# A change to a kernel

A Trainium2 kernel in raw Bass. Each change is traced through the code before it is run; then its result is given, and at the end why.

## The inputs

From the reference program:

~~~python
kernel_name = 'mk_flamingo_gated_d1_seqx_r4_1c35ac'
~~~

The reference program's inputs, by name, type and shape:

~~~text
x: float32 [32, 128, 512]
ctx_2048: float32 [32, 128, 512]
g_xattn: float32 [1]
g_ffn: float32 [1]
L0_xattn_Wq: float32 [512, 128]
L0_xattn_Wkv: float32 [1024, 128]
L0_xattn_Wout: float32 [128, 512]
L0_xattn_bout: float32 [128]
L0_ffn_w_gate: float32 [2048, 512]
L0_ffn_w_up: float32 [2048, 512]
L0_ffn_w_down: float32 [512, 2048]
~~~

## The kernel

This version passes the check below. Parts that the changes do not touch are left out, as marked.

~~~python
import concourse.bass as bass
from concourse import mybir
from contextlib import ExitStack
F32 = mybir.dt.float32
F16 = mybir.dt.float16
BF16 = mybir.dt.bfloat16
F8 = mybir.dt.float8e4
ALU = mybir.AluOpType
ACT = mybir.ActivationFunctionType
AX = mybir.AxisListType
def gated_cross_attention_and_bitlinear_ffn(
    nc, x, ctx, g_xattn, g_ffn, WqT, WkvT, WoutT, bout, w_gateT, w_upT, w_downT, hadamard, eye, y
):
    B, C, N = x.shape
    HID = WqT.shape[1]
    D = 64
    H = HID // D
    NP = H // 2
    NT = N // 128
    FF = w_gateT.shape[1]
    FC = FF // 128
    FS = FF // 512
    LN_EPS = 1e-5
    Q_EPS = 1e-5
    MAGIC = 1536.0
    EXP_SHIFT = 8.0
    cm = ExitStack()
    with cm:
        def sb(name, shape, dt):
            return cm.enter_context(nc.sbuf_tensor(name, shape, dt))
        def pb(name, shape, dt):
            return cm.enter_context(nc.psum_tensor(name, shape, dt))
        def sem(name):
            return cm.enter_context(nc.semaphore(name))
        eye32 = sb("eye32", [128, 128], F32)
        eye16 = sb("eye16", [128, 128], F16)
# ... lines 37 to 68 left out
        neg_max = sb("neg_max", [128, H, NT], F16)
        max_row = sb("max_row", [4 * NT, 2, 128], F16)
# ... lines 71 to 74 left out
        P = sb("P", [128, 2, 2 * N], F32)
        P_hl = sb("P_hl", [128, 2, 2, NT, N], F16)
        rsum = sb("rsum", [128, NT], F32)
        O = sb("O", [128, NT, HID], F32)
        OT = sb("OT", [128, 2, NP, N], F16)
# ... lines 80 to 86 left out
        xq = sb("xq", [128, N], F16)
        xqT = sb("xqT", [128, NT, 128], BF16)
        cs = sb("cs", [128, 8 + FS], F32)
        th = sb("th", [128, 2, 512], F32)
        hb = sb("hb", [128, 2, FF], F32)
        hT = sb("hT", [128, 2, FF], F16)
        hq = hb[:, 0, 0:FF // 2].bitcast(F16)
        hqT = hT[:, 0, :].bitcast(BF16).rearrange("p (a t) -> p a t", a=FC)
        yo = z[:, 1, :]
        A_BANKS, S_BANKS = 2, 2
        psA = pb("psA", [128, A_BANKS, 512], F32)
        psS = pb("psS", [128, S_BANKS, 512], F32)
        psO = pb("psO", [128, 2, 512], F32)
        psC = pb("psC", [128, 2, 512], F32)
        consts_in, attn_w_in = sem("consts_in"), sem("attn_w_in")
        had_copied = sem("had_copied")
        attn_w_split = sem("attn_w_split")
        raw_in = [sem("raw_in_0"), sem("raw_in_1"), sem("raw_in_2")]
        raw_summed, raw_rounded, abs_done = sem("raw_summed"), sem("raw_rounded"), sem("abs_done")
        w_chain = sem("w_chain")
        w_rowsum, w_sum = sem("w_rowsum"), sem("w_sum")
        ones_done, tb_done, tanh_done, w_ready, half_done = sem("ones_done"), sem("tb_done"), sem("tanh_done"), sem("w_ready"), sem("half_done")
        x_in, ctx_in, out_done = sem("x_in"), sem("ctx_in"), sem("out_done")
        a_chain = sem("a_chain")
        a_var, a_rstd = sem("a_var"), sem("a_rstd")
        a_hi, a_lo = sem("a_hi"), sem("a_lo")
        a_filled = sem("a_filled")
        a_split_hi = sem("a_split_hi")
        a_free = sem("a_free")
        heads_in, max_in = [sem("heads_in_0"), sem("heads_in_1")], [sem("max_in_0"), sem("max_in_1")]
        s_filled = sem("s_filled")
        p_done = sem("p_done")
        p_hi, p_lo = sem("p_hi"), sem("p_lo")
        p_used = sem("p_used")
        o_filled = sem("o_filled")
        o_rsum = sem("o_rsum")
        o_hi = sem("o_hi")
        o_free = sem("o_free")
# ... lines 125 to 139 left out
        A_ORDER = [("q", 0), ("k", 0)]
        for p in range(NP):
            between = {1: [("v", p)], 3: [("q", p + 1)], 5: [("k", p + 1)]} if p < NP - 1 else {1: [("v", p)]}
            for i in range(2 * NT):
                A_ORDER += [("max", 2 * NT * p + i)] + between.get(i, [])
            if p == NP // 2:
                A_ORDER.insert(len(A_ORDER) - 7, ("row", 0))
        A_ORDER += [("row", 1)]
        A_USES = len(A_ORDER)
        S_USES = H * NT
        HALF = H * NT // 2
        O_ORDER = []
        for h in range(H):
            O_ORDER.append(("pv", h))
            if h % 2 == 0 and h:
                O_ORDER.append(("oT", h // 2 - 1))
        O_USES = len(O_ORDER)
        C_ORDER = [("oT", NP - 1), ("out", 0), ("zT", 0), ("had", 0), ("xqT", 0)]
        for s in range(FS):
# ... lines 159 to 163 left out
        C_USES = len(C_ORDER)
        SCALAR_FREES = ("had", "had2")
        C_FREES_A = sum(name in SCALAR_FREES for name, _ in C_ORDER)
        C_FREES_V = C_USES - C_FREES_A - 1
        A_CHAIN, C_CHAIN = 2, 13
        FLY = 4
        def at(eng, s, per, n, k):
            v = n * per + k
            if isinstance(v, int):
                if v > 0:
                    eng.wait_ge(s, v)
                return
            eng.wait_ge(s, v)
        def before(u, uses, banks=2):
            return (0, u - banks) if u >= banks else (-1, max(v for v in range(uses) if v % banks == u % banks))
        def o_use(name, i):
            return O_ORDER.index((name, i))
        def c_use(name, i):
            return C_ORDER.index((name, i))
        def c_free_count(u):
            if u == C_USES - 1:
                return y_done, 1, 1
            mine = C_ORDER[u][0] in SCALAR_FREES
            count = sum((name in SCALAR_FREES) == mine for name, _ in C_ORDER[:u + 1])
            return (c_free_a, C_FREES_A, count) if mine else (c_free_v, C_FREES_V, count)
        def a_use(name, i):
            return A_ORDER.index((name, i))
        LAST_PROJECTION = max(u for u, (name, _) in enumerate(A_ORDER) if name in "qkv")
        def max_head(i):
            return 2 * (i // (2 * NT)) + i % 2
        def max_tile(i):
            return i // 2 % NT
        LOADS = [(m, piece) for m in range(3) for piece in (0, 1, 2, 3, 0)]
        W_STEPS = [("w_load", 0), ("w_load", 1), ("w_load", 2)]
        for m in range(3):
            i = 5 * m
            W_STEPS += [("w_abs", i), ("w_load", i + 3), ("w_abs", i + 1), ("w_abs", i + 2), ("w_abs", i + 3),
# ... lines 201 to 204 left out
        TICKS = H * NT
        PV_LAG = 5
        PLAN = [[] for _ in range(TICKS)]
# ... lines 208 to 211 left out
            PLAN[k].append((offset, "b_pv", (j // NT, j % NT)))
            if j % NT == NT - 1 and j // NT % 2 == 0 and j // NT:
                PLAN[k].append((offset, "b_oT", j // NT // 2 - 1))
        PLAN[PV_LAG + 3].append((0, "b_xb", 0))
        PLAN[0].append((0, "a_heads", 1))
        PLAN[1].append((0, "a_maxrow", 1))
        PLAN[PV_LAG + 4].append((2, "a_load", 0))
        for i, (name, j) in enumerate(A_ORDER[:-1]):
            step = {"max": "a_max", "row": "a_maxrow"}.get(name, "a_proj")
            PLAN[2 + i * (TICKS - 2) // (A_USES - 1)].append((1, step, (name, j) if step == "a_proj" else j))
        PLAN[17].append((1, "a_heads", 0))
        for k in range(TICKS):
            PLAN[k].append((0, "b_p", (k // NT, k % NT)))
        for k, name in ((28, "a_stat"), (29, "a_rstd"), (30, "a_norm"), (31, "a_lo")):
            PLAN[k].append((2, name, 0))
        C_START = PV_LAG
        for k, name, i in ([(0, "b_oT", NP - 1), (2, "b_out", 0), (2, "b_out", 1), (2, "b_out", 2), (2, "b_out", 3), (3, "c_stat", 0), (4, "c_rstd", 0), (4, "c_norm", 0),
                            (5, "c_z", 0), (7, "c_zT", 0), (8, "c_had", 0), (10, "c_xqT", 0)]
                           + [(11, "c_gate", 0), (11, "c_up", 0), (12, "c_gate", 1), (12, "c_up", 1),
# ... lines 231 to 237 left out
        def delayed(names):
            plan = [[x for x in tick if x[1] not in names] for tick in PLAN]
            for k, tick in enumerate(PLAN):
                late = [x for x in tick if x[1] in names]
                if k + 1 == TICKS:
                    late = [(offset - 1, name, i) for offset, name, i in late]
                plan[(k + 1) % TICKS][0:0] = late
            return plan
        def run(eng, steps_of, plan=PLAN):
            def iteration(t, parity, check):
                for k, tick in enumerate(plan):
                    for offset, name, i in tick:
                        if name in steps_of and (not check or 0 <= t + offset < B):
                            steps_of[name](t + offset, (parity + offset) % 2, i)
                    if check and t in (-1, 0):
                        part = (t + 1) * TICKS + k
                        for name, i in W_STEPS[part * len(W_STEPS) // (2 * TICKS):(part + 1) * len(W_STEPS) // (2 * TICKS)]:
                            if name in steps_of:
                                steps_of[name](i)
# ... lines 257 to 263 left out
        def butterfly(s):
            w = 128 << s
            a = hb[:, s % 2, :].rearrange("p (g two w) -> p g two w", two=2, w=w)
            o = hb[:, 1 - s % 2, :].rearrange("p (g two w) -> p g two w", two=2, w=w)
            return a, o
        def butterfly_waits(eng, n, s):
            if s == 0:
                at(eng, c_free_v, C_FREES_V, n, c_free_count(c_use("up", FS - 1))[2])
                at(eng, hq_done, 1, n, 0)
            else:
                at(eng, fly_v, FLY, n, s)
                at(eng, fly_p, FLY, n, s)
        def p_read(eng, n, h, jt):
            if jt < NT - 1:
                at(eng, p_used, H, n, h - 1)
            else:
                off, last = (0, h - 2) if h >= 2 else (-1, H + h - 2)
                at(eng, o_filled, O_USES, n, off * O_USES + o_use("pv", last) + 1)
        def columns_bank(p):
            return psO[:, o_use("oT", p) % 2, :] if p < NP - 1 else psC[:, c_use("oT", p) % 2, :]
        def columns_taken(eng, n, p):
            if p < NP - 1:
                at(eng, o_filled, O_USES, n, o_use("oT", p) + 1)
            else:
                at(eng, c_filled, C_USES, n, c_use("oT", p) + 1)
        def projected(u):
            return sum(name in "qkv" for name, _ in A_ORDER[:u + 1])
        def halves_of(tile, par):
            name, i = tile
            if name == "v":
                return v_hi[:, par, i, :, 0:D], v_lo[:, par, i, :, :]
            part = 0 if name == "q" else 2
            return qk[:, part, i, :], qk[:, part + 1, i, :]
        def shaped_as(dst, bank):
            return bank if len(dst.shape) == 2 else bank.rearrange("p (h d) -> p h d", h=H)
        block = cm.enter_context(nc.Block())
# ... lines 300 to 303 left out
        TERNARY = [(w_gateT, wg_t), (w_upT, wu_t), (w_downT, wd_t)]
        def piece_of(w, m, piece):
            kk = FF // TERNARY[m][1].shape[2]
            return w[:, piece * kk:(piece + 1) * kk, :]
        @block.sync
        def _(sp):
            for dst, src in ((eye32[:], eye), (th[:, 0, 0:128], hadamard),
                             (gates[:, 0:1], g_xattn.unsqueeze(0).to_broadcast([128, 1])),
                             (gates[:, 1:2], g_ffn.unsqueeze(0).to_broadcast([128, 1])),
                             (bo[:, 0:1], bout.unsqueeze(1))):
                sp.dma_start(dst, src).then_inc(consts_in, 16)
            sp.dma_start(attn_raw[:, 0:HID], WqT).then_inc(attn_w_in, 16)
            sp.dma_start(attn_raw[:, HID:3 * HID], WkvT).then_inc(attn_w_in, 16)
            sp.dma_start(attn_raw[:, 3 * HID:3 * HID + NP * C].rearrange("p (a c) -> p a c", a=NP),
                         WoutT.rearrange("(a p) c -> p a c", p=128)).then_inc(attn_w_in, 16)
            def w_load(i):
                m, piece = LOADS[i]
                w, t = TERNARY[m]
                if i >= 3:
                    before_m, j = divmod(i - 3, 5)
                    if j == 0:
                        sp.wait_ge(raw_summed, before_m + 1)
                    else:
                        sp.wait_ge(raw_rounded, 4 * before_m + j)
                sp.dma_start(raw[i % 3].rearrange("p (a f) -> p a f", f=t.shape[2]),
                             piece_of(w.rearrange("(a p) f -> p a f", p=128), m, piece)).then_inc(raw_in[i % 3], 16)
            def a_load(n, par, _):
                at(sp, xb_done, 1, n, -1)
                sp.dma_start(xt[:, par, :], x[n]).then_inc(x_in, 16)
                at(sp, a_lo, 2, n, 0)
                sp.dma_start(ct[:], ctx[n]).then_inc(ctx_in, 16)
            def a_heads(n, par, g):
                at(sp, a_free, A_USES, n, a_use("k", 2 * g + 1) + 1)
                sp.sem_inc(passed, 1)
                at(sp, s_filled, S_USES, n, (g + 1) * HALF - S_USES)
                pairs = slice(g * NP // 2, (g + 1) * NP // 2)
                for odd in range(2):
                    heads = slice(4 * g + odd, 4 * g + odd + 3, 2)
                    own = slice(D * odd, D * odd + D)
                    for part, dst in ((2, k1[0:D, heads, :]), (3, k1[D:2 * D, heads, :]), (0, q1[0:D, heads, :]),
                                      (0, q1[D:2 * D, heads, :]), (2, k2[0:D, heads, :]), (1, q2[0:D, heads, :])):
                        sp.dma_start(dst, qk[own, part, pairs, :]).then_inc(heads_in[g], 16)
            def a_maxrow(n, par, g):
                at(sp, a_free, A_USES, n, a_use("row", g) + 1)
                sp.sem_inc(passed, 1)
                at(sp, s_filled, S_USES, n, (g + 1) * HALF - S_USES)
                sp.dma_start(q2[D:D + 1, 4 * g:4 * g + 4, :], max_row[:, g, :]).then_inc(max_in[g], 16)
            def c_down(n, par, q):
                if q < FS - 1:
                    return
                at(sp, y_done, 1, n, 1)
                sp.dma_start(y[n], yo).then_inc(out_done, 16)
            run(sp, dict(w_load=w_load, a_load=a_load, a_heads=a_heads, a_maxrow=a_maxrow, c_down=c_down))
            sp.wait_ge(out_done, 16 * B)
        @block.gpsimd
        def _(pool):
            G = nc.gpsimd
            G.memset(minus_half[:], -0.5).then_inc(half_done, 1)
            G.memset(ln_eps[:], LN_EPS).then_inc(half_done, 1)
            pool.wait_ge(half_done, 2)
            def a_rstd_(n, par, _):
                at(pool, a_chain, A_CHAIN, n, 2)
                G.tensor_tensor(a_rs[:, 0:1], a_mv[:, 1:2], ln_eps[:], ALU.add).then_inc(a_var, 1)
                at(pool, a_var, 1, n, 1)
                at(pool, a_hi, 3, n, 0)
                G.tensor_tensor(a_rs[:, 1:2], a_rs[:, 0:1], minus_half[:], ALU.pow).then_inc(a_rstd, 1)
            def a_lo_(n, par, _):
                at(pool, a_filled, A_USES, n, LAST_PROJECTION + 1 - A_USES)
                at(pool, a_hi, 3, n, 2)
                G.tensor_tensor(x_hl[:, 1, :], xn[:], x_hl[:, 0, :], ALU.subtract).then_inc(a_lo, 1)
                at(pool, a_hi, 3, n, 3)
                G.tensor_tensor(c_hl[:, 1, :], ct[:], c_hl[:, 0, :], ALU.subtract).then_inc(a_lo, 1)
            def b_xb(n, par, _):
                at(pool, c_free_v, C_FREES_V, n, c_free_count(c_use("out", 0))[2] - C_FREES_V)
                at(pool, x_in, 16, n, 16)
                G.tensor_tensor(xb[:], xt[:, par, :], bo[:, 1:2].to_broadcast([128, N]), ALU.add).then_inc(xb_done, 1)
            def c_rstd_(n, par, _):
                at(pool, c_chain, C_CHAIN, n, 2)
                G.tensor_tensor(c_rs[:, 0:1], c_mv[:, 1:2], ln_eps[:], ALU.add).then_inc(c_var, 1)
                at(pool, c_var, 1, n, 1)
                G.tensor_tensor(c_rs[:, 1:2], c_rs[:, 0:1], minus_half[:], ALU.pow).then_inc(c_rstd, 1)
            def c_z(n, par, _):
                at(pool, c_chain, C_CHAIN, n, 3)
                at(pool, out_done, 16, n, 0)
                for stage in range(2):
                    w = 128 << stage
                    a = z[:, stage, :].rearrange("p (g two w) -> p g two w", two=2, w=w)
                    o = z[:, 1 - stage, :].rearrange("p (g two w) -> p g two w", two=2, w=w)
                    if stage:
                        at(pool, z_chain, 4, n, 2)
                    G.tensor_tensor(o[:, :, 0, :], a[:, :, 0, :], a[:, :, 1, :], ALU.add).then_inc(z_chain, 1)
                    G.tensor_tensor(o[:, :, 1, :], a[:, :, 0, :], a[:, :, 1, :], ALU.subtract).then_inc(z_chain, 1)
            def c_fly(n, par, s):
                butterfly_waits(pool, n, s)
                a, o = butterfly(s)
                G.tensor_tensor(o[:, :, 1, :], a[:, :, 0, :], a[:, :, 1, :], ALU.subtract).then_inc(fly_p, 1)
            def b_p(n, par, hj):
                h, jt = hj
                if jt % 2 == 0:
                    return
                c = (h * NT + jt) // 2
                p_read(pool, n, h, jt)
                at(pool, p_hi, S_USES // 2, n, c + 1)
                part = slice(jt - 1, jt + 1)
                G.tensor_tensor(P_hl[:, h % 2, 1, part, :], P[:, c % 2, :].rearrange("p (t i) -> p t i", t=2),
                                P_hl[:, h % 2, 0, part, :], ALU.subtract).then_inc(p_lo, 1)
            pool.wait_ge(tb_done, 1)
            run(pool, dict(b_p=b_p, a_rstd=a_rstd_, a_lo=a_lo_, b_xb=b_xb, c_rstd=c_rstd_, c_z=c_z, c_fly=c_fly),
                plan=delayed(("b_p",)))
        @block.vector
        def _(dve):
            V = nc.vector
# ... lines 416 to 421 left out
            dve.wait_ge(consts_in, 16 * 5)
            V.tensor_copy(eye16[:], eye32[:]).then_inc(ones_done, 1)
            V.tensor_copy(had16[:], th[:, 0, 0:128]).then_inc(had_copied, 1)
            links = [0]
            def link(ins):
                links[0] += 1
                ins.then_inc(w_chain, 1)
                dve.wait_ge(w_chain, links[0])
# ... lines 430 to 436 left out
            link(V.tensor_tensor(wqkv_lo[:], w_in, wqkv_hi[:], ALU.subtract))
            V.tensor_tensor(wo_lo, wo_in, wo_hi, ALU.subtract).then_inc(attn_w_split, 1)
            dve.wait_ge(tanh_done, 1)
            V.tensor_tensor(bo[:, 1:2], bo[:, 0:1], tg[:, 0:1], ALU.mult).then_inc(tb_done, 1)
            dve.wait_ge(tb_done, 1)
            dve.wait_ge(had_copied, 1)
            def w_scale(m):
                dve.wait_ge(abs_done, 4 * (m + 1))
                V.tensor_reduce(ws[:, 12:13], w_abs_sum[:], AX.X, ALU.add).then_inc(w_rowsum, 1)
                dve.wait_ge(w_sum, m + 1)
                link(V.tensor_scalar(ws[:, m:m + 1], psC[:, 0, 0:1], 1.0 / (N * FF), Q_EPS, ALU.mult, ALU.max))
                link(V.tensor_scalar(ws[:, 4 + m:5 + m], ws[:, m:m + 1], 0.5, None, ALU.mult))
                link(V.tensor_scalar(ws[:, 8 + m:9 + m], ws[:, m:m + 1], -0.5, None, ALU.mult))
            def w_round(i):
                m, piece = LOADS[i]
                t = piece_of(TERNARY[m][1], m, piece).rearrange("p a f -> p (a f)")
                dve.wait_ge(raw_in[i % 3], 16 * (i // 3 + 1))
                link(V.tensor_scalar(w_below, raw[i % 3], ws[:, 8 + m:9 + m], None, ALU.is_lt))
                V.scalar_tensor_tensor(t, raw[i % 3], ws[:, 4 + m:5 + m], w_below, ALU.is_gt,
                                       ALU.subtract, saturate=False).then_inc(raw_rounded, 1)
                dve.wait_ge(raw_rounded, 4 * m + i % 5)
            def w_finish(_):
                link(V.tensor_scalar(ws[:, 4:7], ws[:, 0:3], 1.0 / 127.0, None, ALU.mult))
                V.tensor_tensor(ws[:, 7:8], ws[:, 6:7], tg[:, 1:2], ALU.mult).then_inc(w_ready, 1)
                dve.wait_ge(w_ready, 1)
            def a_stat_(n, par, _):
                at(dve, x_in, 16, n, 16)
                V.bn_stats(a_stat[:], xt[:, par, :]).then_inc(a_chain, 1)
                at(dve, a_chain, A_CHAIN, n, 1)
                V.memset(idle[:], 0.0)
                V.bn_aggr(a_mv[:], a_stat[:]).then_inc(a_chain, 1)
            def a_norm(n, par, _):
                at(dve, a_rstd, 1, n, 1)
                V.tensor_scalar(xn[:], xt[:, par, :], a_mv[:, 0:1], a_rs[:, 1:2], ALU.subtract,
                                ALU.mult).then_inc(a_hi, 1)
                at(dve, a_hi, 3, n, 1)
                at(dve, a_filled, A_USES, n, LAST_PROJECTION + 1 - A_USES)
                V.tensor_copy(x_hl[:, 0, :], xn[:]).then_inc(a_hi, 1)
                at(dve, ctx_in, 16, n, 16)
                V.tensor_copy(c_hl[:, 0, :], ct[:]).then_inc(a_hi, 1)
            def a_proj(n, par, tile):
                u = A_ORDER.index(tile)
                at(dve, a_split_hi, 3 * NT, n, projected(u))
                hi, lo = halves_of(tile, par)
                V.tensor_tensor(lo, shaped_as(lo, psA[:, u % A_BANKS, :]), hi, ALU.subtract).then_inc(a_free, 1)
            def a_max(n, par, i):
                h, it, u = max_head(i), max_tile(i), a_use("max", i)
                if i % HALF == 0:
                    at(dve, a_filled, A_USES, n, a_use("row", i // HALF) + 1 - A_USES)
                at(dve, a_filled, A_USES, n, u + 1)
                V.tensor_reduce(neg_max[:, h, it:it + 1], psA[:, u % A_BANKS, :], AX.X, ALU.max,
                                negate=True).then_inc(a_free, 1)
            def a_maxrow(n, par, g):
                u = a_use("row", g)
                at(dve, a_filled, A_USES, n, u + 1)
                at(dve, max_in[g], 16, n, 0)
                V.tensor_copy(max_row[:, g, :], psA[0:4 * NT, u % A_BANKS, 0:64].bitcast(F16)).then_inc(a_free, 1)
            def b_pv(n, par, hi):
                h, it = hi
                if it != NT - 1:
                    return
                u = o_use("pv", h)
                at(dve, o_filled, O_USES, n, u + 1)
                o = psO[:, u % 2, 0:NT * (D + 1)].rearrange("p (t d) -> p t d", t=NT)
                at(dve, o_free, O_USES, n, u)
                V.reciprocal(rsum[:].unsqueeze(2), o[:, :, D:D + 1]).then_inc(o_rsum, 1)
                at(dve, o_rsum, H, n, h + 1)
                if h % 2 == 0:
                    columns_taken(dve, n - 1, h // 2)
                V.tensor_tensor(O[:, :, h * D:(h + 1) * D], o[:, :, 0:D],
                                rsum[:].unsqueeze(2).to_broadcast([128, NT, D]), ALU.mult).then_inc(o_free, 1)
            def b_oT(n, par, p):
                at(dve, o_hi, NP, n, p + 1)
                V.tensor_tensor(OT[:, 1, p, :], columns_bank(p), OT[:, 0, p, :],
                                ALU.subtract).then_inc(o_free if p < NP - 1 else c_free_v, 1)
            def b_out(n, par, p):
                if p < NP - 1:
                    return
                u = c_use("out", 0)
                at(dve, c_filled, C_USES, n, u + 1)
                at(dve, xb_done, 1, n, 1)
                at(dve, y_done, 1, n, 0)
                V.scalar_tensor_tensor(y1[:], psC[:, u % 2, :], tg[:, 0:1], xb[:], ALU.mult,
                                       ALU.add).then_inc(c_free_v, 1)
            def c_stat_(n, par, _):
                at(dve, c_free_v, C_FREES_V, n, c_free_count(c_use("out", 0))[2])
                V.bn_stats(c_stat[:], y1[:]).then_inc(c_chain, 1)
                at(dve, c_chain, C_CHAIN, n, 1)
                V.memset(idle[:], 0.0)
                V.bn_aggr(c_mv[:], c_stat[:]).then_inc(c_chain, 1)
            def c_norm(n, par, _):
                at(dve, c_rstd, 1, n, 1)
                at(dve, c_filled, C_USES, n, c_use("zT", 0) + 1 - C_USES)
                V.tensor_scalar(z[:, 0, :], y1[:], c_mv[:, 0:1], c_rs[:, 1:2], ALU.subtract,
                                ALU.mult).then_inc(c_chain, 1)
            def c_zT(n, par, _):
                at(dve, c_hi, 1 + FS, n, 1)
                V.tensor_tensor(zT[:, 1, :], psC[:, c_use("zT", 0) % 2, :], zT[:, 0, :],
                                ALU.subtract).then_inc(c_free_v, 1)
            def c_had(n, par, _):
                u = c_use("had", 0)
                at(dve, c_filled, C_USES, n, u + 1)
                V.tensor_reduce(cs[:, 0:1], psC[:, u % 2, :], AX.X, ALU.max,
                                apply_absolute_value=True).then_inc(c_chain, 1)
                at(dve, c_chain, C_CHAIN, n, 4)
                V.tensor_scalar(cs[:, 1:2], cs[:, 0:1], float(N) ** -0.5, Q_EPS, ALU.mult,
                                ALU.max).then_inc(c_chain, 1)
                at(dve, c_chain, C_CHAIN, n, 5)
                V.reciprocal(cs[:, 2:3], cs[:, 1:2]).then_inc(c_chain, 1)
# ... lines 546 to 550 left out
            def c_xqT(n, par, _):
                u = c_use("xqT", 0)
                at(dve, c_filled, C_USES, n, u + 1)
                V.tensor_scalar(xqT[:, :, :].rearrange("p a t -> p (a t)"), psC[:, u % 2, 0:N // 2].bitcast(F16),
                                MAGIC, None, ALU.subtract).then_inc(c_free_v, 1)
            def c_gate(n, par, s):
                g = c_use("gate", s)
                at(dve, th_done, FS, n, s + 1)
                V.scalar_tensor_tensor(th[:, 1, :], th[:, 0, :], 1.0, psC[:, g % 2, :], ALU.add,
                                       ALU.mult).then_inc(c_free_v, 1)
            def c_up(n, par, s):
                g, u = c_use("gate", s), c_use("up", s)
                at(dve, c_free_v, C_FREES_V, n, c_free_count(g)[2])
                at(dve, xq_scale, 2, n, 2)
                at(dve, c_filled, C_USES, n, u + 1)
                V.scalar_tensor_tensor(hb[:, 0, 512 * s:512 * s + 512], th[:, 1, :], cs[:, 6:7], psC[:, u % 2, :],
                                       ALU.mult, ALU.mult).then_inc(c_free_v, 1)
            def c_fly(n, par, s):
                butterfly_waits(dve, n, s)
                a, o = butterfly(s)
                V.tensor_tensor(o[:, :, 0, :], a[:, :, 0, :], a[:, :, 1, :], ALU.add).then_inc(fly_v, 1)
            def c_hT(n, par, q):
                at(dve, c_hi, 1 + FS, n, 2 + q)
                fl = slice(512 * q, 512 * q + 512)
                V.tensor_tensor(hT[:, 1, fl], psC[:, c_use("hT", q) % 2, :], hT[:, 0, fl],
                                ALU.subtract).then_inc(c_free_v, 1)
            def c_had2(n, par, q):
                at(dve, c_free_a, C_FREES_A, n, c_free_count(c_use("had2", q))[2])
                V.tensor_reduce(cs[:, 8 + q:9 + q], hb[:, 1, 512 * q:512 * q + 512], AX.X, ALU.max,
                                apply_absolute_value=True).then_inc(f2_max, 1)
            def c_hq(n, par, _):
                at(dve, f2_max, FS, n, FS)
                V.tensor_reduce(cs[:, 0:1], cs[:, 8:8 + FS], AX.X, ALU.max).then_inc(c_chain, 1)
                at(dve, c_chain, C_CHAIN, n, 9)
                V.tensor_scalar(cs[:, 1:2], cs[:, 0:1], 128.0 ** -0.5, Q_EPS, ALU.mult, ALU.max).then_inc(c_chain, 1)
                at(dve, c_chain, C_CHAIN, n, 10)
                V.reciprocal(cs[:, 2:3], cs[:, 1:2]).then_inc(c_chain, 1)
# ... lines 588 to 593 left out
            def c_hqT(n, par, q):
                u = c_use("hqT", q)
                at(dve, c_filled, C_USES, n, u + 1)
                V.tensor_scalar(hqT[:, 4 * q:4 * q + 4, :].rearrange("p a t -> p (a t)"),
                                psC[:, u % 2, 0:256].bitcast(F16), MAGIC, None, ALU.subtract).then_inc(c_free_v, 1)
            def c_down(n, par, q):
                if q < FS - 1:
                    return
                at(dve, c_filled, C_USES, n, C_USES)
                at(dve, out_done, 16, n, 0)
                V.scalar_tensor_tensor(yo, psC[:, (C_USES - 1) % 2, :], cs[:, 7:8], y1[:], ALU.mult,
                                       ALU.add).then_inc(y_done, 1)
# ... lines 606 to 611 left out
        def _(act):
            S = nc.scalar
            act.wait_ge(consts_in, 16 * 5)
            S.activation(tg[:], gates[:], ACT.Tanh).then_inc(tanh_done, 1)
            act.wait_ge(ones_done, 7)
            def w_abs(i):
                m, piece = LOADS[i]
                act.wait_ge(raw_in[i % 3], 16 * (i // 3 + 1))
                if piece == 0:
                    act.wait_ge(had_copied, 1)
                    if m:
                        act.wait_ge(w_rowsum, m)
                S.activation(raw_abs[:], raw[i % 3], ACT.Abs, accum_out=w_abs_sum[:, piece:piece + 1]).then_inc(abs_done, 1)
                act.wait_ge(abs_done, 4 * m + piece + 1)
                if piece == 0:
                    S.copy(w_seen[:], w_abs_sum[:, 0:1]).then_inc(raw_summed, 1)
            def a_proj(n, par, tile):
                u = A_ORDER.index(tile)
                at(act, a_filled, A_USES, n, u + 1)
                name, i = tile
                if name == "q":
                    if i % 2 == 0:
                        at(act, heads_in[i // 2], 16 * 12, n, 0)
                elif name == "v" and i == 0:
                    at(act, o_filled, O_USES, n, o_use("pv", H - 1) + 1 - 2 * O_USES)
                hi, _ = halves_of(tile, par)
                S.copy(hi, shaped_as(hi, psA[:, u % A_BANKS, :])).then_inc(a_split_hi, 1)
            def b_s(n, par, hj):
                h, jt = hj
                u = h * NT + jt
                c = u // 2
                at(act, s_filled, S_USES, n, u + 1)
                if jt % 2 == 0:
                    at(act, p_lo, S_USES // 2, n, c - 1)
                S.activation(P[:, c % 2, (jt % 2) * N:(jt % 2 + 1) * N], psS[:, u % S_BANKS, :], ACT.Exp,
                             bias=shift[:]).then_inc(p_done, 1)
            def b_p(n, par, hj):
                h, jt = hj
                u = h * NT + jt
                c = u // 2
                if jt % 2:
                    p_read(act, n, h, jt)
                    at(act, p_done, S_USES, n, u + 1)
                    S.copy(P_hl[:, h % 2, 0, jt - 1:jt + 1, :],
                           P[:, c % 2, :].rearrange("p (t i) -> p t i", t=2)).then_inc(p_hi, 1)
            def b_oT(n, par, p):
                columns_taken(act, n, p)
                at(act, c_filled, C_USES, n, c_use("out", 0) + 1 - C_USES)
                S.copy(OT[:, 0, p, :], columns_bank(p)).then_inc(o_hi, 1)
            def c_zT(n, par, _):
                at(act, c_filled, C_USES, n, c_use("zT", 0) + 1)
                S.copy(zT[:, 0, :], psC[:, c_use("zT", 0) % 2, :]).then_inc(c_hi, 1)
            def c_had(n, par, _):
                at(act, xq_scale, 2, n, 1)
                S.activation(xq[:], psC[:, c_use("had", 0) % 2, :], ACT.Identity, bias=magic[:],
                             scale=cs[:, 3:4]).then_inc(c_free_a, 1)
            def c_gate(n, par, s):
                g = c_use("gate", s)
                at(act, c_filled, C_USES, n, g + 1)
                at(act, c_free_v, C_FREES_V, n, c_free_count(g)[2] - 1)
                S.activation(th[:, 0, :], psC[:, g % 2, :], ACT.Tanh, scale=cs[:, 4:5]).then_inc(th_done, 1)
            def c_hT(n, par, q):
                u = c_use("hT", q)
                at(act, c_filled, C_USES, n, u + 1)
                S.copy(hT[:, 0, 512 * q:512 * q + 512], psC[:, u % 2, :]).then_inc(c_hi, 1)
            def c_had2(n, par, q):
                u = c_use("had2", q)
                at(act, c_filled, C_USES, n, u + 1)
                S.copy(hb[:, 1, 512 * q:512 * q + 512], psC[:, u % 2, :]).then_inc(c_free_a, 1)
            act.wait_ge(attn_w_split, 1)
            run(act, dict(w_abs=w_abs, a_proj=a_proj, b_s=b_s, b_p=b_p, b_oT=b_oT, c_zT=c_zT, c_had=c_had, c_gate=c_gate, c_hT=c_hT,
                          c_had2=c_had2), plan=delayed(("c_had",)))
        @block.tensor
        def _(pe):
            mm = nc.tensor.matmul
            def split(out, a_hi, a_lo, b_hi, b_lo, first=True, last=True):
                mm(out, a_hi, b_hi, start=first, stop=False)
                mm(out, a_lo, b_hi, start=False, stop=False)
                return mm(out, a_hi, b_lo, start=False, stop=last)
            pe.wait_ge(ones_done, 7)
            pe.wait_ge(attn_w_split, 1)
            def w_scale(m):
                pe.wait_ge(w_rowsum, m + 1)
                mm(psC[:, 0, 0:1], ones32[:], ws[:, 12:13], start=True, stop=True).then_inc(w_sum, 1)
            def w_finish(_):
                pe.wait_ge(w_ready, 1)
            def a_bank(n, use):
                off, u = before(use, A_USES, A_BANKS)
                at(pe, a_free, A_USES, n, off * A_USES + u + 1)
                return psA[:, use % A_BANKS, :]
            def a_proj(n, par, tile):
                use = A_ORDER.index(tile)
                out = a_bank(n, use)
                if use == 0:
                    at(pe, a_hi, 3, n, 3)
                    at(pe, a_lo, 2, n, 2)
                name, i = tile
                cols = slice(128 * i, 128 * i + 128)
                if name == "v":
                    v = slice(2 * HID, 3 * HID)
                    last = split(out, c_hl[:, 0, cols], c_hl[:, 1, cols], wqkv_hi[:, v], wqkv_lo[:, v])
                else:
                    w = slice(cols.start + HID * (name == "k"), cols.stop + HID * (name == "k"))
                    of = x_hl if name == "q" else c_hl
                    last = split(out, wqkv_hi[:, w], wqkv_lo[:, w], of[:, 0, :], of[:, 1, :])
                last.then_inc(a_filled, 1)
            def a_max(n, par, i):
                h, it, use = max_head(i), max_tile(i), a_use("max", i)
                out = a_bank(n, use)
                if i % (2 * NT) == 0:
                    at(pe, a_split_hi, 3 * NT, n, projected(a_use("k", h // 2)))
                rows = slice(D * (h % 2), D * (h % 2) + D)
                mm(out, qk[rows, 0, h // 2, 128 * it:128 * it + 128], qk[rows, 2, h // 2, :],
                   start=True, stop=True).then_inc(a_filled, 1)
            def a_maxrow(n, par, g):
                use = a_use("row", g)
                a_bank(n, use)
                at(pe, a_free, A_USES, n, a_use("max", (g + 1) * HALF - 1) + 1)
                nc.tensor.transpose(psA[0:4 * NT, use % A_BANKS, 0:64].bitcast(F16),
                                    neg_max[:, 4 * g:4 * g + 4, :].rearrange("p h t -> p (h t)"),
                                    eye16[:]).then_inc(a_filled, 1)
            def b_s(n, par, hj):
                h, jt = hj
                use = h * NT + jt
                if jt == 0 and h % 4 == 0:
                    at(pe, heads_in[h // 4], 16 * 12, n, 16 * 12)
                    at(pe, max_in[h // 4], 16, n, 16)
                off, u = before(use, S_USES, S_BANKS)
                at(pe, p_done, S_USES, n, off * S_USES + u + 1)
                keys = slice(128 * jt, 128 * jt + 128)
                mm(psS[:, use % S_BANKS, :], k1[:, h, keys], q1[:, h, :], start=True, stop=False)
                mm(psS[:, use % S_BANKS, :], k2[:, h, keys], q2[:, h, :], start=False, stop=True).then_inc(s_filled, 1)
            def b_pv(n, par, hj):
                h, jt = hj
                use = o_use("pv", h)
                if jt == 0:
                    off, u = before(use, O_USES)
                    at(pe, o_free, O_USES, n, off * O_USES + u + 1)
                    if h == 0:
                        at(pe, a_free, A_USES, n, a_use("v", NT - 1) + 1)
                if jt % 2 == 0:
                    at(pe, p_lo, S_USES // 2, n, (h * NT + jt) // 2 + 1)
                if jt == 0:
                    mm(psO[:, use % 2, 0:NT * (D + 1)], zeros[:, 0:128], zeros[:], start=True, stop=False)
                for it in range(NT):
                    out = psO[:, use % 2, it * (D + 1):(it + 1) * (D + 1)]
                    hi, lo = (P_hl[:, h % 2, half, jt, 128 * it:128 * it + 128] for half in range(2))
                    mm(out, hi, v_hi[:, par, jt, h, :], start=False, stop=False)
                    mm(out[:, 0:D], hi, v_lo[:, par, jt, h, :], start=False, stop=False)
                    last = mm(out, lo, v_hi[:, par, jt, h, :], start=False,
                              stop=jt == NT - 1 and it == NT - 1)
                if jt == 1:
                    last.then_inc(p_used, 1)
                elif jt == NT - 1:
                    last.then_inc(o_filled, 1)
            def c_bank(n, name, i):
                use = c_use(name, i)
                off, u = before(use, C_USES)
                s, per, count = c_free_count(u)
                at(pe, s, per, n, off * per + count)
                return psC[:, use % 2, :]
            def b_oT(n, par, p):
# ... lines 774 to 780 left out
                for it in range(NT):
                    last = nc.tensor.transpose(out[:, 128 * it:128 * it + 128], O[:, it, 128 * p:128 * p + 128],
                                               eye32[:])
                last.then_inc(filled, 1)
            def b_out(n, par, p):
                if p == 0:
                    c_bank(n, "out", 0)
                    at(pe, o_free, O_USES, n, O_USES)
                elif p == NP - 1:
                    at(pe, c_free_v, C_FREES_V, n, c_free_count(c_use("oT", NP - 1))[2])
                last = split(psC[:, c_use("out", 0) % 2, :], wout_hi[:, p, :], wout_lo[:, p, :],
                             OT[:, 0, p, :], OT[:, 1, p, :], p == 0, p == NP - 1)
                if p == NP - 1:
                    last.then_inc(c_filled, 1)
            def c_zT(n, par, _):
                out = c_bank(n, "zT", 0)
                at(pe, z_chain, 4, n, 4)
                for b in range(NT):
                    last = nc.tensor.transpose(out[:, 128 * b:128 * b + 128], z[:, 0, 128 * b:128 * b + 128], eye32[:])
                last.then_inc(c_filled, 1)
            def hadamard128(out, t, col):
                mm(out, t[:, 0, col:col + 128], had16[:], start=True, stop=False)
                return mm(out, t[:, 1, col:col + 128], had16[:], start=False, stop=True)
            def c_had(n, par, _):
                out = c_bank(n, "had", 0)
                at(pe, c_free_v, C_FREES_V, n, c_free_count(c_use("zT", 0))[2])
                for b in range(NT):
                    last = hadamard128(out[:, 128 * b:128 * b + 128], zT, 128 * b)
                last.then_inc(c_filled, 1)
            def c_xqT(n, par, _):
                out = c_bank(n, "xqT", 0)
                at(pe, c_free_a, C_FREES_A, n, 1)
                for b in range(NT):
                    last = nc.tensor.transpose(out[:, 64 * b:64 * b + 64].bitcast(F16), xq[:, 128 * b:128 * b + 128],
                                               eye16[:])
                last.then_inc(c_filled, 1)
            def features(n, name, s, w):
                out = c_bank(n, name, s)
                pe.sem_inc(pe_passed, 1)
                for b in range(NT):
                    last = mm(out, xqT[:, b, :], w[:, b, 512 * s:512 * s + 512], start=b == 0, stop=b == NT - 1)
                last.then_inc(c_filled, 1)
            def c_gate(n, par, s):
                if s == 0:
                    at(pe, c_free_v, C_FREES_V, n, c_free_count(c_use("xqT", 0))[2])
                features(n, "gate", s, wg_t)
            def c_up(n, par, s):
                features(n, "up", s, wu_t)
            def c_hT(n, par, q):
                out = c_bank(n, "hT", q)
                if q == 0:
                    at(pe, fly_v, FLY, n, FLY)
                    at(pe, fly_p, FLY, n, FLY)
                for b in range(4):
                    last = nc.tensor.transpose(out[:, 128 * b:128 * b + 128],
                                               hb[:, 0, 512 * q + 128 * b:512 * q + 128 * b + 128], eye32[:])
                last.then_inc(c_filled, 1)
            def c_had2(n, par, q):
                out = c_bank(n, "had2", q)
                at(pe, c_free_v, C_FREES_V, n, c_free_count(c_use("hT", q))[2])
                for b in range(4):
                    last = hadamard128(out[:, 128 * b:128 * b + 128], hT, 512 * q + 128 * b)
                last.then_inc(c_filled, 1)
            def c_hqT(n, par, q):
                out = c_bank(n, "hqT", q)
                at(pe, hq_done, 1, n, 1)
                for b in range(4):
                    last = nc.tensor.transpose(out[:, 64 * b:64 * b + 64].bitcast(F16),
                                               hq[:, 512 * q + 128 * b:512 * q + 128 * b + 128], eye16[:])
                last.then_inc(c_filled, 1)
            def c_down(n, par, q):
                if q == 0:
# ... lines 853 to 865 left out
def kernel(x, ctx_2048, g_xattn, g_ffn, L0_xattn_Wq, L0_xattn_Wkv, L0_xattn_Wout, L0_xattn_bout,
# ... lines 867 to 881 left out
    args = {k: nc.dram_tensor("in_" + k, v.shape, mybir.dt.from_np(v.dtype), kind="ExternalInput").ap()
            for k, v in arrays.items()}
    y = nc.dram_tensor("out_y", x.shape, F32, kind="ExternalOutput").ap()
# ... lines 885 to 888 left out
~~~

## The check

Each version is built for the chip and then run in the instruction-level simulator with its race detector on. The run must end, and the outputs must be finite and agree with the reference within bounds. A version can fail by a data race, a semaphore race, a deadlock, NaN or inf, wrong values, a read of memory that it has not written, or a refusal by the build. The simulator fills memory that was never written with NaN and refuses most reads of bytes that still belong to an earlier tile.

## Change 1, to the kernel above

~~~diff
--- before.py
+++ after.py
@@ -93,8 +93,9 @@
         hq = hb[:, 0, 0:FF // 2].bitcast(F16)
         hqT = hT[:, 0, :].bitcast(BF16).rearrange("p (a t) -> p a t", a=FC)
         yo = z[:, 1, :]
-        A_BANKS, S_BANKS = 2, 2
-        psA = pb("psA", [128, A_BANKS, 512], F32)
+        J_BANKS, M_BANKS, S_BANKS = 1, 2, 1
+        psJ = pb("psJ", [128, J_BANKS, 512], F32)
+        psM = pb("psM", [128, M_BANKS, 512], F32)
         psS = pb("psS", [128, S_BANKS, 512], F32)
         psO = pb("psO", [128, 2, 512], F32)
         psC = pb("psC", [128, 2, 512], F32)
@@ -110,9 +111,9 @@
         a_chain = sem("a_chain")
         a_var, a_rstd = sem("a_var"), sem("a_rstd")
         a_hi, a_lo = sem("a_hi"), sem("a_lo")
-        a_filled = sem("a_filled")
+        j_filled, m_filled = sem("j_filled"), sem("m_filled")
         a_split_hi = sem("a_split_hi")
-        a_free = sem("a_free")
+        j_free, m_free = sem("j_free"), sem("m_free")
         heads_in, max_in = [sem("heads_in_0"), sem("heads_in_1")], [sem("max_in_0"), sem("max_in_1")]
         s_filled = sem("s_filled")
         p_done = sem("p_done")
@@ -146,6 +147,9 @@
                 A_ORDER.insert(len(A_ORDER) - 7, ("row", 0))
         A_ORDER += [("row", 1)]
         A_USES = len(A_ORDER)
+        J_ORDER = [use for use in A_ORDER if use[0] in "qkv"]
+        M_ORDER = [use for use in A_ORDER if use[0] not in "qkv"]
+        J_USES, M_USES = len(J_ORDER), len(M_ORDER)
         S_USES = H * NT
         HALF = H * NT // 2
         O_ORDER = []
@@ -186,9 +190,10 @@
             mine = C_ORDER[u][0] in SCALAR_FREES
             count = sum((name in SCALAR_FREES) == mine for name, _ in C_ORDER[:u + 1])
             return (c_free_a, C_FREES_A, count) if mine else (c_free_v, C_FREES_V, count)
-        def a_use(name, i):
-            return A_ORDER.index((name, i))
-        LAST_PROJECTION = max(u for u, (name, _) in enumerate(A_ORDER) if name in "qkv")
+        def j_use(name, i):
+            return J_ORDER.index((name, i))
+        def m_use(name, i):
+            return M_ORDER.index((name, i))
         def max_head(i):
             return 2 * (i // (2 * NT)) + i % 2
         def max_tile(i):
@@ -286,8 +291,6 @@
                 at(eng, o_filled, O_USES, n, o_use("oT", p) + 1)
             else:
                 at(eng, c_filled, C_USES, n, c_use("oT", p) + 1)
-        def projected(u):
-            return sum(name in "qkv" for name, _ in A_ORDER[:u + 1])
         def halves_of(tile, par):
             name, i = tile
             if name == "v":
@@ -333,7 +336,7 @@
                 at(sp, a_lo, 2, n, 0)
                 sp.dma_start(ct[:], ctx[n]).then_inc(ctx_in, 16)
             def a_heads(n, par, g):
-                at(sp, a_free, A_USES, n, a_use("k", 2 * g + 1) + 1)
+                at(sp, j_free, J_USES, n, j_use("k", 2 * g + 1) + 1)
                 sp.sem_inc(passed, 1)
                 at(sp, s_filled, S_USES, n, (g + 1) * HALF - S_USES)
                 pairs = slice(g * NP // 2, (g + 1) * NP // 2)
@@ -344,7 +347,7 @@
                                       (0, q1[D:2 * D, heads, :]), (2, k2[0:D, heads, :]), (1, q2[0:D, heads, :])):
                         sp.dma_start(dst, qk[own, part, pairs, :]).then_inc(heads_in[g], 16)
             def a_maxrow(n, par, g):
-                at(sp, a_free, A_USES, n, a_use("row", g) + 1)
+                at(sp, m_free, M_USES, n, m_use("row", g) + 1)
                 sp.sem_inc(passed, 1)
                 at(sp, s_filled, S_USES, n, (g + 1) * HALF - S_USES)
                 sp.dma_start(q2[D:D + 1, 4 * g:4 * g + 4, :], max_row[:, g, :]).then_inc(max_in[g], 16)
@@ -368,7 +371,7 @@
                 at(pool, a_hi, 3, n, 0)
                 G.tensor_tensor(a_rs[:, 1:2], a_rs[:, 0:1], minus_half[:], ALU.pow).then_inc(a_rstd, 1)
             def a_lo_(n, par, _):
-                at(pool, a_filled, A_USES, n, LAST_PROJECTION + 1 - A_USES)
+                at(pool, j_filled, J_USES, n, 0)
                 at(pool, a_hi, 3, n, 2)
                 G.tensor_tensor(x_hl[:, 1, :], xn[:], x_hl[:, 0, :], ALU.subtract).then_inc(a_lo, 1)
                 at(pool, a_hi, 3, n, 3)
@@ -470,27 +473,27 @@
                 V.tensor_scalar(xn[:], xt[:, par, :], a_mv[:, 0:1], a_rs[:, 1:2], ALU.subtract,
                                 ALU.mult).then_inc(a_hi, 1)
                 at(dve, a_hi, 3, n, 1)
-                at(dve, a_filled, A_USES, n, LAST_PROJECTION + 1 - A_USES)
+                at(dve, j_filled, J_USES, n, 0)
                 V.tensor_copy(x_hl[:, 0, :], xn[:]).then_inc(a_hi, 1)
                 at(dve, ctx_in, 16, n, 16)
                 V.tensor_copy(c_hl[:, 0, :], ct[:]).then_inc(a_hi, 1)
             def a_proj(n, par, tile):
-                u = A_ORDER.index(tile)
-                at(dve, a_split_hi, 3 * NT, n, projected(u))
+                u = j_use(*tile)
+                at(dve, a_split_hi, J_USES, n, u + 1)
                 hi, lo = halves_of(tile, par)
-                V.tensor_tensor(lo, shaped_as(lo, psA[:, u % A_BANKS, :]), hi, ALU.subtract).then_inc(a_free, 1)
+                V.tensor_tensor(lo, shaped_as(lo, psJ[:, u % J_BANKS, :]), hi, ALU.subtract).then_inc(j_free, 1)
             def a_max(n, par, i):
-                h, it, u = max_head(i), max_tile(i), a_use("max", i)
+                h, it, u = max_head(i), max_tile(i), m_use("max", i)
                 if i % HALF == 0:
-                    at(dve, a_filled, A_USES, n, a_use("row", i // HALF) + 1 - A_USES)
-                at(dve, a_filled, A_USES, n, u + 1)
-                V.tensor_reduce(neg_max[:, h, it:it + 1], psA[:, u % A_BANKS, :], AX.X, ALU.max,
-                                negate=True).then_inc(a_free, 1)
+                    at(dve, m_filled, M_USES, n, m_use("row", i // HALF) + 1 - M_USES)
+                at(dve, m_filled, M_USES, n, u + 1)
+                V.tensor_reduce(neg_max[:, h, it:it + 1], psM[:, u % M_BANKS, :], AX.X, ALU.max,
+                                negate=True).then_inc(m_free, 1)
             def a_maxrow(n, par, g):
-                u = a_use("row", g)
-                at(dve, a_filled, A_USES, n, u + 1)
+                u = m_use("row", g)
+                at(dve, m_filled, M_USES, n, u + 1)
                 at(dve, max_in[g], 16, n, 0)
-                V.tensor_copy(max_row[:, g, :], psA[0:4 * NT, u % A_BANKS, 0:64].bitcast(F16)).then_inc(a_free, 1)
+                V.tensor_copy(max_row[:, g, :], psM[0:4 * NT, u % M_BANKS, 0:64].bitcast(F16)).then_inc(m_free, 1)
             def b_pv(n, par, hi):
                 h, it = hi
                 if it != NT - 1:
@@ -626,8 +629,8 @@
                 if piece == 0:
                     S.copy(w_seen[:], w_abs_sum[:, 0:1]).then_inc(raw_summed, 1)
             def a_proj(n, par, tile):
-                u = A_ORDER.index(tile)
-                at(act, a_filled, A_USES, n, u + 1)
+                u = j_use(*tile)
+                at(act, j_filled, J_USES, n, u + 1)
                 name, i = tile
                 if name == "q":
                     if i % 2 == 0:
@@ -635,7 +638,7 @@
                 elif name == "v" and i == 0:
                     at(act, o_filled, O_USES, n, o_use("pv", H - 1) + 1 - 2 * O_USES)
                 hi, _ = halves_of(tile, par)
-                S.copy(hi, shaped_as(hi, psA[:, u % A_BANKS, :])).then_inc(a_split_hi, 1)
+                S.copy(hi, shaped_as(hi, psJ[:, u % J_BANKS, :])).then_inc(a_split_hi, 1)
             def b_s(n, par, hj):
                 h, jt = hj
                 u = h * NT + jt
@@ -695,13 +698,15 @@
                 mm(psC[:, 0, 0:1], ones32[:], ws[:, 12:13], start=True, stop=True).then_inc(w_sum, 1)
             def w_finish(_):
                 pe.wait_ge(w_ready, 1)
-            def a_bank(n, use):
-                off, u = before(use, A_USES, A_BANKS)
-                at(pe, a_free, A_USES, n, off * A_USES + u + 1)
-                return psA[:, use % A_BANKS, :]
+            def m_bank(n, use):
+                off, u = before(use, M_USES, M_BANKS)
+                at(pe, m_free, M_USES, n, off * M_USES + u + 1)
+                return psM[:, use % M_BANKS, :]
             def a_proj(n, par, tile):
-                use = A_ORDER.index(tile)
-                out = a_bank(n, use)
+                use = j_use(*tile)
+                off, u = before(use, J_USES, J_BANKS)
+                at(pe, j_free, J_USES, n, off * J_USES + u + 1)
+                out = psJ[:, use % J_BANKS, :]
                 if use == 0:
                     at(pe, a_hi, 3, n, 3)
                     at(pe, a_lo, 2, n, 2)
@@ -714,22 +719,21 @@
                     w = slice(cols.start + HID * (name == "k"), cols.stop + HID * (name == "k"))
                     of = x_hl if name == "q" else c_hl
                     last = split(out, wqkv_hi[:, w], wqkv_lo[:, w], of[:, 0, :], of[:, 1, :])
-                last.then_inc(a_filled, 1)
+                last.then_inc(j_filled, 1)
             def a_max(n, par, i):
-                h, it, use = max_head(i), max_tile(i), a_use("max", i)
-                out = a_bank(n, use)
+                h, it, use = max_head(i), max_tile(i), m_use("max", i)
+                out = m_bank(n, use)
                 if i % (2 * NT) == 0:
-                    at(pe, a_split_hi, 3 * NT, n, projected(a_use("k", h // 2)))
+                    at(pe, a_split_hi, J_USES, n, j_use("k", h // 2) + 1)
                 rows = slice(D * (h % 2), D * (h % 2) + D)
                 mm(out, qk[rows, 0, h // 2, 128 * it:128 * it + 128], qk[rows, 2, h // 2, :],
-                   start=True, stop=True).then_inc(a_filled, 1)
+                   start=True, stop=True).then_inc(m_filled, 1)
             def a_maxrow(n, par, g):
-                use = a_use("row", g)
-                a_bank(n, use)
-                at(pe, a_free, A_USES, n, a_use("max", (g + 1) * HALF - 1) + 1)
-                nc.tensor.transpose(psA[0:4 * NT, use % A_BANKS, 0:64].bitcast(F16),
+                use = m_use("row", g)
+                at(pe, m_free, M_USES, n, m_use("max", (g + 1) * HALF - 1) + 1)
+                nc.tensor.transpose(psM[0:4 * NT, use % M_BANKS, 0:64].bitcast(F16),
                                     neg_max[:, 4 * g:4 * g + 4, :].rearrange("p h t -> p (h t)"),
-                                    eye16[:]).then_inc(a_filled, 1)
+                                    eye16[:]).then_inc(m_filled, 1)
             def b_s(n, par, hj):
                 h, jt = hj
                 use = h * NT + jt
@@ -748,7 +752,7 @@
                     off, u = before(use, O_USES)
                     at(pe, o_free, O_USES, n, off * O_USES + u + 1)
                     if h == 0:
-                        at(pe, a_free, A_USES, n, a_use("v", NT - 1) + 1)
+                        at(pe, j_free, J_USES, n, j_use("v", NT - 1) + 1)
                 if jt % 2 == 0:
                     at(pe, p_lo, S_USES // 2, n, (h * NT + jt) // 2 + 1)
                 if jt == 0:
~~~

### Trace

**1. Hunks in order.**
- PSUM: `psA` (2 banks) becomes `psJ` (1) and `psM` (2). `S_BANKS` drops from 2 to 1.
- Semaphores: `a_filled`/`a_free` split into `j_filled`/`m_filled` and `j_free`/`m_free`.
- `J_ORDER` and `M_ORDER` are filtered from `A_ORDER`. `a_use`, `projected` and `LAST_PROJECTION` go; `j_use` and `m_use` come.
- sync: `a_heads` waits `j_free`, `a_maxrow` waits `m_free`.
- gpsimd and vector: reuse of `x_hl`/`c_hl` waits `j_filled`, J_USES, k=0.
- vector `a_proj`, `a_max`, `a_maxrow`: new banks and counters. scalar `a_proj`: `psJ`.
- tensor: `a_bank` becomes `m_bank`; `a_proj` inlines its bank wait; `a_max` uses both counters; `a_maxrow` loses its bank call and keeps one `m_free` wait; `b_pv` waits `j_free`.

**2. PSUM space.** 1+2+1+2+2 = 8 banks of 2 KiB. That is all of PSUM, as before (2+2+2+2), so it fits.

**3. Sizes and orders.** N = 512 gives NT = 4, and `halves_of` with the 12 of `3 * NT` gives NP = 4, H = 8. `J_ORDER` = q0 k0 v0 q1 k1 v1 q2 k2 v2 q3 k3 v3, so J_USES = 12, equal to the old `3 * NT`.
For p = 2 the loop appends max16, max17, v2, max18, max19, q3, max20, max21, k3, max22, max23. `A_ORDER.insert(len(A_ORDER) - 7, ("row", 0))` puts row 0 before the last seven, which is between max18 and max19.
Hence `M_ORDER` is max0..max18 at uses 0..18, row0 at 19, max19..max31 at 20..32, row1 at 33. M_USES = 34.

**4. psJ with one bank.** Does each fill wait for the previous drain? `before(use, 12, 1)` gives use−1, and for use 0 gives (−1, 11). First trip: k0 waits `j_free` ≥ 1, set by the vector subtract of q0, which itself waits `a_split_hi` ≥ 1. Middle: q2, use 6, waits 6. Last: v3, use 11, waits 11; next n's q0 waits 12. Both readers of the bank, scalar copy then vector subtract, precede `j_free`. Every wait points at a step earlier in the shared plan, so no cycle appears here.

**5. psS with one bank.** `b_s` use u waits `p_done` for u−1; use 0 of n waits `n*32`. The scalar Exp of u−1 needs `s_filled` of u−1 and `p_lo` ≥ c−1, whose gpsimd step is delayed by a tick but belongs to pair c−2. The order remains backwards only.

**6. Input reuse.** `at(pool, j_filled, J_USES, n, 0)` is 12n: all projections of the previous item. The old wait covered the same last projection. v reads `c_hl` too and is counted.

**7. qk reuse against `a_max` reads.** The scalar copy of q0 for n+1 no longer counts the max matmuls of n. Yet those matmuls stand earlier on TensorE than the q0 matmul whose `j_filled` is waited for. The Trainium skill's TensorE page states that MATMULs start and complete in program order, so that increment covers them. The DMA readers are covered by `heads_in` at even q.

**8. `a_max` banks.** use 2 waits `m_free` ≥ 3−2 = 1. max16, use 16, waits 15; max17, use 17 (bank 1), waits 16; max18, use 18 (bank 0), waits 17. These are correct, each waiting only for its own bank's previous user.

**9. `a_maxrow` on TensorE.** The removed `a_bank(n, use)` took one wait with it. What remains is `at(pe, m_free, M_USES, n, m_use("max", (g + 1) * HALF - 1) + 1)`.
Row 1: use 33, bank 1; its bank's earlier user is use 31 (max30). The remaining wait is `m_use("max", 31) + 1` = 33, which covers use 31. Closed.
Row 0: use 19, bank 19 % 2 = 1; the earlier user of bank 1 is use 17, max17. The wait is `m_use("max", 15) + 1` = 16. Release of use 17 needs 18. It falls short by two.

**10. Does something else order it?** On TensorE between max17 and row 0 stand v2 and max18. v2 is J use 8, waiting `j_free` ≥ 8, the drain of k2. In `A_ORDER` k2 comes after max13, long before max17. max18 waits `m_free` ≥ 17, which is max16's reduction, not max17's. So neither reaches the vector reduction of max17.
Ticks: `A_ORDER` indices 25 (max17), 26 (v2), 27 (max18), 28 (row0) give 18, 19, 20, 20. At t = −1, n = 0, the checked loop drops `b_` steps of offset 0, since −1 is below zero. What it can add on TensorE is only `w_scale`/`w_finish`; part of W_STEPS is left out, so an incidental wait there is not visible. In later trips c steps may incidentally wait for a later vector step; their ticks are partly left out too. No printed line supplies the order.

**11. The effect.** The transpose writes `psM[0:16, 1, 0:64]` bitcast to F16, while vector's `V.tensor_reduce(neg_max..., psM[:, 1, :])` for max17 may be reading that bank. These are the same bytes in quadrant 0. TensorE writing and VectorE reading one bank × quadrant is the collision that the Trainium skill's PSUM page describes, and the values would be damaged as well.

**12. Remaining places.** Reading `neg_max` heads 0..3 needs max0..15, and 16 covers it. max20 (use 21) waits `m_free` ≥ 20, row 0's copy. The vector counters follow `M_ORDER`. `b_pv` waits `j_free` 12, v3. sync's `a_heads` waits k1 = 5 and k3 = 11. All of these hold.

**13. Weighing.** The bank budget, the counters and the plan order hold, and no deadlock or semaphore with mixed incrementers shows. Row 0's transpose into bank 1 is unordered with max17's reduction, met already in the first item. The forecast is a data race on PSUM, reported before any value comparison.

Verdict before the run: it fails with a data race (chance of passing: 5 in 100).

### Result

The version failed with a data race.

~~~text
PsumBankConflict: PSUM bank conflict (core 0): DVE READ(psM) and the earlier PE WRITE(psM) both use PSUM bank 2, partitions 0-31, and nothing orders them: the earlier instruction is PE instruction #48 and engine DVE is only synchronized with PE instructions through #43.
Prior Instruction I-6278 :  PE Matmult wait:S[m_free]>=16 out=[dt.float16@psM_set+1024:[[2048, 16], [1, 128]]] in=[dt.float16@eye16_set:[[128, 128], [1, 128]], dt.float16@neg_max_set:[[32, 128], [1, 16]]] start_tensor_calc=True stop_tensor_calc=True is_transpose=True tile_size=(128, 32) tile_position=(0, 0)  update:S[m_filled]++1
Current Instruction I-1502 : DVE TensorReduce wait:S[m_filled]>=18 out=[dt.float16@neg_max_set+20:[[32, 128], [1, 1]]] in=[dt.float32@psM_set+512:[[1024, 128], [1, 512]]] op=AluOpType.max axis=AxisListType.X negate=True  update:S[m_free]++1
~~~

## Trying a fix

Step 9 found this fault. PE #48 is the row 0 transpose, sent off at `m_free` >= 16. The DVE reduction of max17 (`m_filled` >= 18, `psM_set+512`) still reads that bank, PSUM bank 2. Row 0 must wait for 18, as the removed bank call did; row 1 is covered.

~~~diff
--- before.py
+++ after.py
@@ -731,4 +731,5 @@
             def a_maxrow(n, par, g):
                 use = m_use("row", g)
+                m_bank(n, use)
                 at(pe, m_free, M_USES, n, m_use("max", (g + 1) * HALF - 1) + 1)
                 nc.tensor.transpose(psM[0:4 * NT, use % M_BANKS, 0:64].bitcast(F16),
~~~

For row 0, `before(19, 34, 2)` gives use 17, so TensorE waits for `m_free` >= 18, the release by max17. That step stands earlier in the vector plan and needs nothing from row 0, so no cycle arises. Row 1 gains a redundant wait for 32. No space or increment changes. The remaining risk is a fault hidden behind this one, likely only in left-out lines; the other recounted waits for `psJ`, `psM` and `psS` cover their banks. Chance of passing: 92 in 100.

The patched version deadlocked.

~~~text
DeadlockException: Deadlock detected!
simulate(): machine quiescent with 29 timeline(s) still parked — deadlock:
  core 0 I-115: parked on SemWait { wait: SyncWait { sync_type: semaphore, id: 108, ant_name: Some("raw_rounded"), wait_mode: sem_ge_imm, wait_value: Some(5), wait_reg: None }, receive_overhead_ns: 0 }
  core 0 I-1568: parked on SemWait { wait: SyncWait { sync_type: semaphore, id: 112, ant_name: Some("w_sum"), wait_mode: sem_ge_imm, wait_value: Some(2), wait_reg: None }, receive_overhead_ns: 7 }
  core 0 I-1570: parked on DeviceAcquire { device: Engine { engine: DVE, component: WAIT_STAGE }, role: OTHER, parts: DeviceParts { mask: 65535, mode: 0 } }
  core 0 I-1572: parked on DeviceAcquire { device: Engine { engine: DVE, component: WAIT_STAGE }, role: OTHER, parts: DeviceParts { mask: 65535, mode: 0 } }
[cut]
~~~

### A second try, on top of the first

The bank conflict is gone and a deadlock behind it shows. The cut message parks I-1568, in `w_scale(1)`, on `w_sum` >= 2, so TensorE has not reached its own `w_scale(1)`; I-115, a `w_load`, waits for rounding behind it. Max17's reduction I-1502 precedes I-1568, so the added wait is likely not the block. `A_ORDER` indices 0 and 1 both give tick 2. With one `psJ` bank, TensorE's k0 waits in that tick for q0's subtract. Vector's `run` line is left out; likely it delays that subtract by a tick, while `W_STEPS` are not delayed. `w_scale(1)` likely falls at tick 2 of t = 0: vector waits there for TensorE, TensorE in k0 for vector. Other projections lie at least a tick apart. Moving k0 to tick 3 keeps the single bank.

~~~diff
--- before.py
+++ after.py
@@ -224,5 +224,5 @@
         for i, (name, j) in enumerate(A_ORDER[:-1]):
             step = {"max": "a_max", "row": "a_maxrow"}.get(name, "a_proj")
-            PLAN[2 + i * (TICKS - 2) // (A_USES - 1)].append((1, step, (name, j) if step == "a_proj" else j))
+            PLAN[2 + i * (TICKS - 2) // (A_USES - 1) + (i == 1)].append((1, step, (name, j) if step == "a_proj" else j))
         PLAN[17].append((1, "a_heads", 0))
         for k in range(TICKS):
~~~

A delayed step stands at the front of the next tick, so q0's subtract in tick 3 comes before TensorE's k0 has to be passed by any later weight step. k0 is appended to tick 3 before max0, so `A_ORDER` stays in order, and v0 in tick 4 follows k0's drain. No count or bank changes. The main risk is that the left-out plan lines differ from what the deadlock suggests. Chance of passing: 77 in 100.

The patched version passed the check.

The runs show the conflict gone with the first patch and the deadlock gone with the second; the patched version was not run on a chip. Together they cure both faults; q0 and k0 lose their shared tick. Vector's delay and the place of `w_scale(1)` remain guesses at left-out lines, and the move of k0 was never run alone. The first try's "as the removed bank call did" holds only in effect: that call waited for `a_free` >= 27. No other printed place needs mending.

## Why change 1 failed

Row 0 must wait for the last reader of its bank as well as for the `neg_max` rows it transposes. This rests on the message and on the Trainium skill's PSUM page: a TensorE write and a VectorE read in one bank and quadrant at once raise an error and return wrong data. In the passing kernel `a_bank(n, use)` waited for `a_free` >= 27, a count that included max17's release. A run on a chip would be harmed whenever the two overlap; the transpose could also overwrite scores not yet reduced.

The second fault has another rule: an engine may not wait for a step that its partner reaches only after a later step of the waiting engine. With one bank, k0's fill has to wait for q0's subtract. In the passing kernel k0 had the other bank of `psA`, and waited only for the previous item's row 1 copy, so a late subtract did not hold TensorE there. That vector's subtract is late rests on the left-out `run` line, so this cycle is likely, not proven; the passing run after k0 was moved agrees with it.

The trace in hindsight. The forecast of a data race was right. Step 9 decided it, with "It falls short by two", and the first message bears that out in the first item.

Step 10 rested partly on left-out W_STEPS and c-step lines and said so; the result settles that doubt for the first item, where no other wait supplied the order.

The trace named no second fault. Step 4 argued from "a step earlier in the shared plan", and step 13 said that "no deadlock" shows; the deadlock after the first patch contradicts that conclusion. Engines may run a delayed plan, as the printed `delayed(("b_p",))` and `delayed(("c_had",))` show, while `W_STEPS` keep their places. Vector's own plan is left out, so an order argued from a shared plan was not secured there. The patched version passed once k0 no longer shared q0's tick.

To carry over. When a shared PSUM rotation is split and a use loses its bank-reuse wait because another wait on the same semaphore remains, recompute that remaining count for every such use against the bank's previous user: here it sufficed for row 1 and not for row 0. Where the split leaves fewer banks for a kind of use, also check that each engine's own order, delays and interleaved steps included, lets the previous user drain without needing a TensorE step that comes after the next fill.
